# A change to a kernel

A Trainium2 kernel in raw Bass. Each change is traced through the code before it is run; then its result is given, and at the end why.

## The inputs

From the reference program:

~~~python
kernel_name = 'mk_adaln_d2_jaxref_r8_0104d7'
~~~

The reference program's inputs, by name, type and shape:

~~~text
L0_attn_x: float32 [8, 512, 128]
L0_attn_Wqkv: float32 [128, 384]
L0_attn_Wproj: float32 [128, 128]
L0_attn_bproj: float32 [128]
L0_attn_alpha: float32 [16]
L0_attn_beta: float32 [16]
L0_attn_gamma: float32 [16]
L0_attn_A: float32 [4, 16, 16]
L0_attn_Wphi1: float32 [4, 16, 8]
L0_attn_bphi1: float32 [4, 8]
L0_attn_Wphi2: float32 [4, 8, 2]
L0_attn_bphi2: float32 [4, 2]
L0_attn_Wpsi1: float32 [4, 16, 16]
L0_attn_bpsi1: float32 [4, 16]
L0_attn_ln_g: float32 [4, 16]
L0_attn_ln_b: float32 [4, 16]
L0_attn_Wpsi2: float32 [4, 16, 2]
L0_attn_bpsi2: float32 [4, 2]
L0_attn_mixing: float32 [4]
L0_attn_temp_scale: float32 []
L0_ffn_router_kernel_DE: float32 [128, 8]
L0_ffn_kernel_gating_EDF: float32 [8, 128, 256]
L0_ffn_kernel_up_EDF: float32 [8, 128, 256]
L0_ffn_kernel_down_EFD: float32 [8, 256, 128]
L0_c: float32 [8, 128]
L0_wmod: float32 [128, 768]
L1_attn_w_qkv: float32 [384, 128]
L1_attn_w_out: float32 [128, 128]
L1_attn_b_out: float32 [128]
L1_ffn_router_w: float32 [32, 128]
L1_ffn_router_bias: float32 [32]
L1_ffn_gate_w: float32 [32, 128, 128]
L1_ffn_up_w: float32 [32, 128, 128]
L1_ffn_down_w: float32 [32, 128, 128]
L1_ffn_sgate_w: float32 [512, 128]
L1_ffn_sup_w: float32 [512, 128]
L1_ffn_sdown_w: float32 [128, 512]
L1_c: float32 [8, 128]
L1_wmod: float32 [128, 768]
~~~

## The kernel

This version passes the check below. Parts that the changes do not touch are left out, as marked.

~~~python
from contextlib import ExitStack
import concourse.bass as bass
from concourse import mybir
F32 = mybir.dt.float32
F32R = mybir.dt.float32r
U32 = mybir.dt.uint32
ALU = mybir.AluOpType
ACT = mybir.ActivationFunctionType
AX = mybir.AxisListType
P = 128
NH = 16
HD = P // NH
HG = 4
NG = NH // HG
TOK = 512
NT = TOK // P
TEMPERATURE = 0.72
EPS = 1e-5
EXPERTS = [8, 32]
PER_EXPERT = [2, 1]
SHARED = [0, 4]
TOPK = [2, 4]
CHUNKS = [EXPERTS[l] * PER_EXPERT[l] + SHARED[l] for l in range(2)]
SHIFT_ROWS = 2
COPY0 = 8
M_SA, M_CA, M_GA, M_GAB, M_SB, M_CB, M_GB, M_PER = 0, 1, 2, 3, 4, 5, 6, 7
M_VAL = 14
M_COLS = 16
GT = NT * HG
NS = NG * GT
TLAG = GT + 6
PV_LAG = [2, 3]
P_TILES = 8
KZ_SLOTS = 3
Q_SLOT = [0, 1, 2, 0]
CHUNK_STEP = [4, 2]
CHUNK0 = 16
LAGS = [{"gate": 0, "silu": 1, "wide": 1, "weigh": 2, "up": 2, "hidden": 3, "down": 5},
        {"gate": 0, "silu": 1, "wide": 1, "weigh": 2, "up": 1, "hidden": 2, "down": 3}]
LAST_SLOT = 97
X_KINDS = ("mean1", "centre1", "var1", "rstd1", "norm1", "h_hi", "h_lo", "route_mm", "route1", "route2", "route3",
           "route4", "route5", "route_exp", "route_exp2", "w_tr", "w_hi", "w_lo", "gate", "silu", "wide", "weigh", "up", "hidden",
           "down", "result")
C_ID, C_ONES = 0, 128
C_LOQ, C_LOK, C_LOS, C_LOW, C_ONE2 = 256, 257, 258, 259, 260
C_HEAD = 264
C_RQ, C_RK = 280, 296
C_RT = 312
C_BM = 440
C_IOTA = 504
C_SEL = 536
C_COLS = 568
K_WQ, K_WK, K_P1, K_P2, K_A, K_PS1, K_PS2 = 0, 128, 256, 288, 296, 360, 424
K_BP1, K_BP2, K_BS1, K_G, K_B, K_BS2, K_MIX, K_TEMP, K_GAMMA = 432, 433, 434, 435, 436, 437, 438, 439, 440
K_BO = 441
K_C = 443
K_COLS = 459
A_Q, A_K, A_V, A_O, A_COLS = 0, 512, 1024, 1152, 1280
def kernel_body(nc, xT, attw, alpha, beta, modw, consts, kaw, ffg, ffu, ffd0, ffg1, ffu1, ffd1,
                                 router0, router1, rbias, outT):
    NB = xT.shape[0]
    ctx = ExitStack()
    with ctx:
        def sb(name, shape, dt=F32):
            return ctx.enter_context(nc.sbuf_tensor(name, shape, dt))
        def sem(name):
            return ctx.enter_context(nc.semaphore(name))
        x1T = nc.dram_tensor("x1T", [NB, P, TOK], F32, kind="Internal").ap()
        ps = ctx.enter_context(nc.psum_tensor("ps", [P, 8, TOK], F32))
        B_S = [[0, 1], [0]]
        B_ST, B_PV, B_MISC, B_ACC = 2, 4, 5, 7
        B_G, B_U = [6, 1], [6, 6]
        cst = sb("cst", [P, C_COLS])
        ident = cst[:, C_ID:C_ID + P]
        ones = cst[:, C_ONES:C_ONES + P]
        selr = sb("selr", [P, 32], F32R)
        aw = sb("aw", [P, A_COLS])
        bet = sb("bet", [P, NH])
        rw = [sb(f"rw{l}", [P, EXPERTS[l]]) for l in range(2)]
        rb = sb("rb", [P, EXPERTS[1]])
        MC = max(CHUNKS)
        whi = sb("whi", [P, 2, MC, P], F32R)
        wlo = sb("wlo", [P, 2, MC, P], F32R)
        wdn = sb("wdn", [P, MC, P])
# ... lines 85 to 92 left out
        kd = sb("kd", [P, 2, NB, NH])
        xn = sb("xn", [P, TOK])
        xa = sb("xa", [P, TOK])
        xe = sb("xe", [P, TOK])
        xc = sb("xc", [P, TOK])
        sq = sb("sq", [P, TOK])
        h = sb("h", [P, TOK])
        hhi = sb("hhi", [P, TOK], F32R)
        hlo = sb("hlo", [P, TOK], F32R)
        wst = sb("wst", [P, TOK], F32R)
        ebuf = sb("ebuf", [P, 4, TOK])
        sil, hid = ebuf[:, 0:2, :], ebuf[:, 2:4, :]
        h1 = ebuf[:, 3, :]
        pr = sb("pr", [P, P_TILES, TOK])
        stage = pr[:, :, :].rearrange("p a c -> p (a c)")
        alph = stage[:, 3 * TOK:4 * TOK]
# ... lines 109 to 126 left out
        r2 = sb("r2", [P, NT])
# ... lines 128 to 132 left out
        wd = sb("wd", [P, NT, P])
        c_in = sem("c_in")
        w_in = sem("w_in")
        g_in = sem("g_in")
# ... lines 137 to 139 left out
        pdve = sem("pdve")
# ... lines 141 to 152 left out
        N_CONST = 9
# ... lines 154 to 156 left out
        D_HM, D_KD, D_QK, D_AX, D_PS, D_SQ, D_LNG, D_TERM, D_ALL = (
            PRE["hm"], PRE["kd"], PRE["qk"], PRE["ax"], PRE["psi"], PRE["sq"], PRE["lng"], PRE["term"], PRE["all"])
        def sems(l):
            names = ("xn_in xa_in x_out mbnr mbar mbxr mom0 cent0 sqd0 logv0 rstd0 norm0 hr0 "
                     "mom1 cent1 sqd1 logv1 rstd1 norm1 hr1 stk_mm stk_t stk_r kzr s_mm s_red "
                     "sh_b sh_c sh_mm sh_t sh_r sh_q st_mm p_r pv o_c o_tr o_rc o_n a_tr a_ev proj xa1 xa2 "
                     "hhir hlor rt_mm rt_d rt_e w_c w_tr w_t w_r wb g_mm u_mm sil_r a_r t_r h_r dn xf").split()
            if l == 1:
                names += ["sq_p", "y_p", "ln_p", "e_r", "l_r"]
            return {n: sem(f"{n}{l}") for n in names}
        S = [sems(0), sems(1)]
        wsp = sem("wsp")
        wspd = sem("wspd")
        wstg = [sem(f"wstg{n}") for n in range(4)]
        ffw = [(ffg, ffu, ffd0), (ffg1, ffu1, ffd1)]
        PIECE = 4
        def pieces(l):
            return [(m, c0, min(PIECE, CHUNKS[l] - c0)) for m in range(2) for c0 in range(0, CHUNKS[l], PIECE)]
        def split_count(l, n):
            return l * len(pieces(0)) + n
        def staged(n):
            return ebuf[:, n % 4, :]
        srcx = [xT, x1T]
        dstx = [x1T, outT]
        STK = [("k", 0), ("q", 0), ("v", 0)] + [(w, t) for t in range(1, NG) for w in "kq"]
        STK_K = [STK.index(("k", t)) for t in range(NG)]
        STK_Q = [STK.index(("q", t)) for t in range(NG)]
        SPLITS = [n for n, (w, _) in enumerate(STK) if w != "v"]
        def at(b, per, k):
            reg, off = b
            return off * per + k if reg is None else reg * per + (off * per + k)
        def index(b):
            reg, off = b
            return off if reg is None else reg + off
        def is_batch(b, k):
            return b[0] is None and b[1] == k
        def wait(eng, semaphore, value):
            if not isinstance(value, int) or value > 0:
                eng.wait_ge(semaphore, value)
        def slots(l, attention, experts, following, weights):
            EC, NCH, STEP = EXPERTS[l] * PER_EXPERT[l], CHUNKS[l], CHUNK_STEP[l]
            for g in range(LAST_SLOT + 1):
                chunk = {kind: (g - CHUNK0 - lag) // STEP for kind, lag in LAGS[l].items()
                         if experts and g >= CHUNK0 + lag and (g - CHUNK0 - lag) % STEP == 0
                         and (g - CHUNK0 - lag) // STEP < NCH}
                u = g - TLAG
                if attention:
                    for t in range(NG):
                        if t >= 1 and g == GT * t - 9:
                            yield "k_hi", t
                        if t >= 1 and g == GT * t - 7:
                            yield "q_hi", t
                        if g == GT * t + 19:
# ... lines 210 to 212 left out
                    if g == 95:
                        yield "a_copy", 0
                if following and g in (87, 89):
                    yield "k_hi" if g == 87 else "q_hi", 0
                if experts and g == 17:
                    yield "w_hi", 0
                if "silu" in chunk:
                    yield "silu", chunk["silu"]
                if attention:
                    if l == 1 and 1 <= u <= NS:
                        yield "cubic", u - 1
                    if g < NS:
                        yield "score", g
                    if 0 <= u < NS:
                        yield "turned", u
                    if l == 1 and u >= 3 and u % 2 and (u - 3) // 2 < NS // 2:
                        yield "recip", (u - 3) // 2
                if weights and g >= 3 and (g - 3) % 4 == 0 and (g - 3) // 4 < len(pieces(l)):
                    yield "split", (g - 3) // 4
                if "weigh" in chunk and chunk["weigh"] < EC:
                    yield "weigh", chunk["weigh"]
                if "hidden" in chunk:
                    yield "hidden", chunk["hidden"]
                v = u - 5 - l
                if attention and v >= 0 and v % 4 == 0 and v // 4 < NG * NT:
                    yield "pv", v // 4
# ... lines 239 to 256 left out
                        yield "k_lo" if g == 87 else "q_lo", 0
                    if g == 93:
                        yield "v_copy", 0
                if experts:
                    for slot, kind in ((1, "centre1"), (5, "rstd1"), (6, "norm1"), (7, "h_hi"), (8, "h_lo"),
                                       (11, "route1"), (12, "route_exp"), (12, "route2"), (13, "route3"),
                                       (14, "route4"), (15, "route_exp2"), (15, "route5"), (17, "w_lo"),
                                       (CHUNK0 + STEP * (NCH - 1) + LAGS[l]["down"] + 2, "result")):
                        if g == slot:
                            yield kind, 0
                if attention and g == 97:
                    yield "add", 0
                if attention:
                    for t in range(NG):
                        if t >= 1 and g == GT * t - 10:
                            yield "k_mm", t
                        if t >= 1 and g == GT * t - 8:
                            yield "q_mm", t
                        if g == GT * t + 18:
# ... lines 276 to 284 left out
                        if g == slot:
                            yield kind, 0
                if experts:
                    for slot, kind in ((0, "mean1"), (4, "var1"), (10, "route_mm"), (16, "w_tr")):
                        if g == slot:
                            yield kind, 0
                if "wide" in chunk and chunk["wide"] < EC:
                    yield "wide", chunk["wide"]
                for kind in ("down", "gate", "up"):
                    if kind in chunk:
                        yield kind, chunk[kind]
        N_KINDS = ("mean0", "centre0", "var0", "rstd0", "norm0")
        def phases(eng, emit, before):
            def phase(l, attention, experts, following, weights=False):
                for kind, n in slots(l, attention, experts, following, weights):
                    first = n == 0 and kind in ("k_mm", "k_hi", "k_lo", "q_mm", "q_hi", "q_lo", "v_mm", "v_copy")
                    if first or kind in N_KINDS:
                        ln, b = following
                    elif kind in X_KINDS:
                        ln, b = l, experts
                    else:
                        ln, b = l, attention
                    emit(ln, kind, n, b)
            phase(0, None, None, (0, (None, 0)))
            for l in range(2):
                phase(l, (None, 0), None, (l, (None, 1)), True)
                before(l, (None, 1))
                with eng.Fori(1, NB - 1) as i:
                    before(l, (i, 0))
                    phase(l, (i, 0), (i, -1), (l, (i, 1)))
                before(l, (None, NB - 1))
                phase(l, (None, NB - 1), (None, NB - 2), None)
                phase(l, None, (None, NB - 1), (1, (None, 0)) if l == 0 else None)
        @block.sync
        def _(sp):
            sp.dma_start(cst[:, :], consts).then_inc(c_in, 16)
            sp.dma_start(kw, kaw).then_inc(c_in, 16)
            for l in range(2):
                sp.dma_start(stage[:, l * 768:(l + 1) * 768], modw[l]).then_inc(c_in, 16)
            sp.dma_start(aw[:, :], attw[0]).then_inc(c_in, 16)
            sp.dma_start(alph, alpha.partition_broadcast(P)).then_inc(c_in, 16)
            sp.dma_start(bet[:, :], beta.partition_broadcast(P)).then_inc(c_in, 16)
            sp.dma_start(rw[0][:, :], router0).then_inc(c_in, 16)
            sp.dma_start(rw[1][:, :], router1).then_inc(c_in, 16)
            sp.dma_start(rb[:, :], rbias.partition_broadcast(P)).then_inc(w_in, 16)
            sp.dma_start(xn[:, :], xT[0, :, :]).then_inc(px_in, 16)
            with sp.Fori(1, NB) as i:
                sp.wait_ge(lcent, i)
                sp.dma_start(xn[:, :], xT[i, :, :]).then_inc(px_in, 16)
            sp.wait_ge(lcent, NB)
            def load_next(l, b):
                wait(sp, S[l]["cent0"], at(b, 1, 0))
                if l == 1:
                    sp.wait_ge(S[0]["x_out"], at(b, 16, 16))
                    sp.wait_ge(S[0]["cent0"], NB)
                sp.dma_start(xn[:, :], srcx[l][index(b), :, :]).then_inc(S[l]["xn_in"], 16)
            def load_attention(l, b):
                wait(sp, S[l]["xa1"], at(b, 1, 0))
                if l == 1:
                    sp.wait_ge(S[0]["x_out"], at(b, 16, 16))
                    sp.wait_ge(S[0]["xa1"], NB)
                sp.dma_start(xa[:, :], srcx[l][index(b), :, :]).then_inc(S[l]["xa_in"], 16)
            def store(l, b):
                sp.wait_ge(S[l]["xf"], at(b, 1, 1))
                sp.dma_start(dstx[l][index(b), :, :], xe[:, :]).then_inc(S[l]["x_out"], 16)
            load_next(0, (None, 0))
            for l in range(2):
                s = S[l]
                if l == 0:
                    sp.wait_ge(pdve, D_ALL)
                load_attention(l, (None, 0))
                load_next(l, (None, 1))
                if l == 1:
                    sp.wait_ge(S[0]["dn"], NB * CHUNKS[0])
                    sp.wait_ge(S[0]["h_r"], NB * CHUNKS[0])
                for n, (m, c0, k) in enumerate(pieces(l)):
                    if n >= 4:
                        sp.wait_ge(wsp, split_count(l, n - 3))
                        sp.wait_ge(wspd, split_count(l, n - 3))
                    sp.dma_start(staged(n), ffw[l][m][:, c0 * P:(c0 + k) * P]).then_inc(wstg[n % 4], 16)
                    if n == 3:
                        sp.dma_start(wdn[:, 0:CHUNKS[l], :].rearrange("p a b -> p (a b)"), ffw[l][2]).then_inc(g_in, 16)
                with sp.Fori(1, NB - 1) as i:
                    load_attention(l, (i, 0))
                    load_next(l, (i, 1))
                    store(l, (i, -1))
                load_attention(l, (None, NB - 1))
                store(l, (None, NB - 2))
                if l == 0:
                    sp.wait_ge(s["proj"], NB)
                    sp.dma_start(aw[:, :], attw[1]).then_inc(w_in, 16)
                    load_next(1, (None, 0))
                store(l, (None, NB - 1))
                sp.wait_ge(s["x_out"], NB * 16)
        @block.gpsimd
        def _(pool):
            s0 = nc.gpsimd.memset(kz[:, :, :, :].bitcast(F32).rearrange("p a b c -> p (a b c)"), 0.0)
            s0.then_inc(zero_p, 1)
            nc.gpsimd.memset(vx[:, :, :, :], 0.0).then_inc(zero_p, 1)
            pool.wait_ge(zero_p, 2)
            nc.gpsimd.memset(vx[:, :, :, HD:HD + 1], 1.0).then_inc(ones_set, 1)
            nc.gpsimd.memset(shc[:, :, :], 0.0).then_inc(ones_set, 1)
            nc.gpsimd.memset(wd[:, :, :], 0.0).then_inc(ones_set, 1)
            def emit(l, kind, n, b):
                s = S[l]
                if kind == "k_lo":
                    wait(pool, s["sh_q"], at(b, 4, max(n - 1, 0)))
                    pool.wait_ge(s["stk_r"], at(b, 9, STK_K[n] + 1))
                    wait(pool, s["st_mm"], at(b, NS, GT if n == KZ_SLOTS else 0))
                    pool.nop(nofuse=True)
                    for j in range(HG):
                        q = slice(32 * j, 32 * j + 32)
                        nc.gpsimd.tensor_copy(kz[q, n % KZ_SLOTS, j, :], kst[q, n % 2, :]).then_inc(s["kzr"], 1)
                elif kind == "shift_lo":
                    pool.wait_ge(s["kzr"], at(b, 16, 4 * min(n + 2, NG)))
                    pool.wait_ge(s["sh_r"], at(b, 4, n + 1))
                    q = Q_SLOT[n]
                    nc.gpsimd.tensor_tensor(qst[:, q, :], qst[:, q, :].bitcast(F32), shr[:, :].bitcast(F32),
                                            ALU.add).then_inc(s["sh_q"], 1)
            phases(pool, emit, lambda l, b: None)
        @block.tensor
        def _(pe):
            mm = nc.tensor.matmul
            pe.wait_ge(c_in, 16 * N_CONST)
            pe.wait_ge(pact, ACT_SILU)
            for l in range(2):
# ... lines 411 to 414 left out
            def moments(i):
                pe.wait_ge(px_in, i * 16 + 16)
                wait(pe, lcent, i)
                mm(ps[:, 6, :], ones, xn[:, :], start=True, stop=True).then_inc(lmean, 1)
                pe.wait_ge(lsq, i + 1)
                wait(pe, llog, i)
                mm(ps[:, 7, :], ones, sq[:, :], start=True, stop=True).then_inc(lvar, 1)
            moments(0)
            with pe.Fori(1, NB) as i:
                moments(i)
            pe.wait_ge(pdve, D_HM)
            mm(ps[:, 1, 0:NB], kw[:, K_WQ:K_WQ + P], hsum[:, :], start=True, stop=True)
            mm(ps[:, 1, NB:2 * NB], kw[:, K_WK:K_WK + P], hsum[:, :], start=True, stop=True).then_inc(ppe, 1)
            pe.wait_ge(pdve, D_KD)
            for n, c in enumerate((C_RQ, C_RK)):
                last = mm(ps[0:16, 2, 0:P], cst[:, c:c + 16], kd[:, n, :, :].rearrange("p a b -> p (a b)"),
                          start=(n == 0), stop=(n == 1))
            last.then_inc(ppe, 1)
            pe.wait_ge(pdve, D_QK)
            mm(ps[0:32, 3, 0:P], kw[0:16, K_P1:K_P1 + 32], kt[0:16, 0, :], start=True, stop=True).then_inc(ppe, 1)
            mm(ps[0:64, 4, 0:P], kw[0:16, K_A:K_A + 64], kt[0:16, 0, :], start=True, stop=True).then_inc(ppe, 1)
            pe.wait_ge(pdve, D_AX)
            mm(ps[0:64, 5, 0:P], kw[0:64, K_PS1:K_PS1 + 64], kt[0:64, 1, :], start=True, stop=True).then_inc(ppe, 1)
# ... lines 438 to 449 left out
            def take(semaphore, value):
                wait(pe, *misc)
                misc[:] = [semaphore, value]
            def emit(l, kind, n, b):
                s = S[l]
                E, NCH = EXPERTS[l], CHUNKS[l]
                EC = E * PER_EXPERT[l]
# ... lines 457 to 527 left out
                elif kind == "proj":
                    take(s["xa1"], at(b, 1, 1))
                    mm(m, aw[:, A_O:A_O + P], o[:, :], start=True, stop=True).then_inc(s["proj"], 1)
                elif kind == "route_mm":
                    pe.wait_ge(s["hr1"], at(b, 1, 1))
                    take(s["rt_d"], at(b, RT_N[l], 1))
                    for q in range(NT):
                        last = mm(m[:, q * E:(q + 1) * E], h1[:, q * P:(q + 1) * P], rw[l][:, :],
                                  start=True, stop=True)
                    last.then_inc(s["rt_mm"], 1)
                elif kind == "w_tr":
                    pe.wait_ge(s["w_c"], at(b, 1, 1))
                    take(s["w_r"], at(b, 1, 1))
                    for q in range(NT):
                        last = nc.tensor.transpose(m[:, q * P:(q + 1) * P], wd[:, q, :], ident)
                    last.then_inc(s["w_tr"], 1)
                elif kind == "wide":
                    if n == 0:
                        pe.wait_ge(s["w_r"], at(b, 1, 1))
                    take(s["t_r"], at(b, EC, n + 1))
                    e = n // PER_EXPERT[l]
                    mm(m, selr[:, e:e + 1].to_broadcast([P, P]), wst[:, :], start=True, stop=True)\
                        .then_inc(s["wb"], 1)
                elif kind in ("gate", "up"):
                    g = kind == "gate"
                    if g and n == 0:
                        pe.wait_ge(s["hhir"], at(b, 1, 1))
                        pe.wait_ge(s["hlor"], at(b, 1, 1))
                    if l == 0 and not g:
                        pe.wait_ge(s["a_r"], at(b, NCH, n + 1))
                    elif n >= 1:
                        pe.wait_ge(s["a_r" if l == 1 and g else "h_r"], at(b, NCH, n))
                    bank = ps[:, B_G[l] if g else B_U[l], :]
                    w = 0 if g else 1
                    mm(bank, wlo[:, w, n, :], hhi[:, :], start=True, stop=False)
                    mm(bank, whi[:, w, n, :], hlo[:, :], start=False, stop=False)
                    mm(bank, whi[:, w, n, :], hhi[:, :], start=False, stop=True).then_inc(s["g_mm" if g else "u_mm"], 1)
                elif kind == "down":
                    pe.wait_ge(s["h_r"], at(b, NCH, n + 1))
                    mm(ps[:, B_ACC, :], wdn[:, n, :], hid[:, n % 2, :], start=(n == 0), stop=(n == NCH - 1))\
                        .then_inc(s["dn"], 1)
            def before(l, b):
                misc[:] = [S[l]["xa1"], at(b, 1, 0)]
                if is_batch(b, 1):
                    pe.wait_ge(wsp, split_count(l, len(pieces(l))))
                    pe.wait_ge(wspd, split_count(l, len(pieces(l))))
                    pe.wait_ge(g_in, 16 * (l + 1))
            pe.wait_ge(pdve, D_ALL)
            phases(pe, emit, before)
        @block.scalar
        def _(act):
# ... lines 579 to 606 left out
            def emit(l, kind, n, b):
                s = S[l]
                E, NCH = EXPERTS[l], CHUNKS[l]
# ... lines 610 to 647 left out
                elif kind == "sums":
# ... lines 649 to 651 left out
                    else:
                        wait(act, s["proj"], at(b, 1, 0))
                    nc.scalar.activation(o[:, :], ps[:, B_PV, :], ACT.Copy).then_inc(s["o_c"], 1)
                elif kind == "a_copy":
                    act.wait_ge(s["a_tr"], at(b, 1, 1))
# ... lines 657 to 660 left out
                    else:
                        nc.scalar.activation(o[:, :], m, ACT.Copy).then_inc(s["a_ev"], 1)
                elif kind == "split":
                    w, c0, k = pieces(l)[n]
                    act.wait_ge(wstg[n % 4], 16 * (split_count(l, n) // 4) + 16)
                    nc.scalar.activation(whi[:, w, c0:c0 + k, :].rearrange("p a b -> p (a b)"), staged(n),
                                         ACT.Copy).then_inc(wsp, 1)
                elif kind == "h_hi":
                    act.wait_ge(s["norm1"], at(b, 1, 1))
                    act.wait_ge(s["mbxr"], at(b, 1, 1))
                    o0 = l * M_PER + M_SB
                    nc.scalar.activation(hhi[:, :], xc[:, :], ACT.Identity, scale=mbx[:, o0 + 1:o0 + 2],
                                         bias=mbx[:, o0:o0 + 1]).then_inc(s["hhir"], 1)
                elif kind == "route_exp" or (kind == "route_exp2" and l == 0):
                    act.wait_ge(s["rt_d"], at(b, RT_N[l], RT_EXP if kind == "route_exp" else RT_EXP2))
                    nc.scalar.activation(ex[:, :, 0:E], lg[:, :, 0:E], ACT.Exp).then_inc(s["rt_e"], 1)
                elif kind == "w_hi":
                    act.wait_ge(s["w_tr"], at(b, 1, 1))
                    nc.scalar.activation(wst[:, :], m, ACT.Copy, scale=cst[:, C_LOW:C_LOW + 1]).then_inc(s["w_t"], 1)
                elif kind == "gate":
                    act.wait_ge(s["g_mm"], at(b, NCH, n + 1))
                    if n >= 2:
                        act.wait_ge(s["h_r"], at(b, NCH, n - 1))
                    v = sil[:, n % 2, :]
                    if l == 0:
                        nc.scalar.activation(v, ps[:, B_G[l], :], ACT.Tanh, scale=0.5).then_inc(s["sil_r"], 1)
                    else:
                        nc.scalar.activation(v, ps[:, B_G[l], :], ACT.Exp, scale=-1.0).then_inc(s["e_r"], 1)
                        act.wait_ge(s["e_r"], at(b, NCH, n + 1))
                        nc.scalar.activation(v, v, ACT.Ln, bias=1.0).then_inc(s["l_r"], 1)
                        act.wait_ge(s["l_r"], at(b, NCH, n + 1))
                        nc.scalar.activation(v, v, ACT.Exp, scale=-1.0).then_inc(s["sil_r"], 1)
            act.wait_ge(pdve, D_ALL)
            phases(act, emit, lambda l, b: None)
        @block.vector
        def _(dve):
            ve = nc.vector
            count = [0]
            def link(ins, name=None):
                count[0] += 1
                ins.then_inc(pdve, 1)
                dve.wait_ge(pdve, count[0])
                if name:
                    assert PRE[name] == count[0], (name, count[0])
            dve.wait_ge(c_in, 16 * N_CONST)
            link(ve.tensor_copy(selr[:, :], cst[:, C_SEL:C_SEL + 32]))
            link(ve.scalar_tensor_tensor(out=aw[:, A_Q:A_Q + 512], in0=aw[:, A_Q:A_Q + 512],
                                         scalar=float(HD) ** -0.5 / TEMPERATURE, in1=alph,
                                         op0=ALU.mult, op1=ALU.mult))
            dve.wait_ge(pact, ACT_ABS)
            for l in range(2):
                mp = ps[:, 0, l * 6 * NB:(l + 1) * 6 * NB].rearrange("p (a b) -> p b a", a=6)
# ... lines 713 to 723 left out
            def normed(i):
                dve.wait_ge(lmean, i + 1)
                wait(dve, lh, 2 * i)
                ve.tensor_tensor(xc[:, :], xn[:, :], ps[:, 6, :], ALU.subtract).then_inc(lcent, 1)
                ve.tensor_copy(mba[:, 0:M_VAL], modb[:, bass.ds(i, 1), 0:M_VAL].rearrange("p a b -> p (a b)")).then_inc(lh, 1)
                dve.wait_ge(lcent, i + 1)
                dve.wait_ge(lrs, i + 1)
                ve.tensor_tensor(xc[:, :], xc[:, :], sq[:, :], ALU.mult).then_inc(lnorm, 1)
                dve.wait_ge(lnorm, i + 1)
                dve.wait_ge(lh, 2 * i + 1)
# ... lines 734 to 741 left out
            link(ve.tensor_scalar(hsum[:, :], hsum[:, :], 1.0 / TOK, None, ALU.mult), "hm")
# ... lines 743 to 749 left out
            link(ve.tensor_copy(kt[0:16, 0, :], ps[0:16, 2, 0:P]), "qk")
            dve.wait_ge(ppe, PE_AX)
            link(ve.tensor_copy(kt[0:64, 1, :], ps[0:64, 4, 0:P]), "ax")
            dve.wait_ge(ppe, PE_PS)
            link(ve.tensor_scalar(kt[0:64, 2, :], ps[0:64, 5, 0:P], kw[0:64, K_BS1:K_BS1 + 1], None, ALU.add), "psi")
            dve.wait_ge(ppe, PE_MU)
            link(ve.tensor_tensor(kt[0:64, 3, :], kt[0:64, 2, :], ps[0:64, 4, 0:P], ALU.subtract))
            link(ve.tensor_tensor(kt[0:64, 4, :], kt[0:64, 3, :], kt[0:64, 3, :], ALU.mult), "sq")
# ... lines 758 to 775 left out
            def rt(s, l, b, step, ins):
                ins.then_inc(s["rt_d"], 1)
                dve.wait_ge(s["rt_d"], at(b, RT_N[l], step))
            def emit(l, kind, n, b):
                s = S[l]
                E, NCH = EXPERTS[l], CHUNKS[l]
                EC = E * PER_EXPERT[l]
                m = ps[:, B_MISC, :]
                def bc(t):
                    return t.unsqueeze(2).to_broadcast([P, NT, E])
                le, ee, re, me = lg[:, :, 0:E], ex[:, :, 0:E], rsc[:, :, 0:E], msk[:, :, 0:E]
                K = TOPK[l]
# ... lines 788 to 816 left out
                    ve.tensor_tensor(hlo[:, :], h1, hhi[:, :].bitcast(F32), ALU.subtract).then_inc(s["hlor"], 1)
# ... lines 818 to 928 left out
                elif kind == "route5":
                    if l == 0:
                        dve.wait_ge(s["rt_e"], at(b, 2, 2))
                        rt(s, l, b, 13, ve.tensor_tensor(re, ee, me, ALU.mult))
                    rt(s, l, b, 14 - l, ve.tensor_reduce(r1[:, :], re, AX.X, ALU.add))
                    if l == 0:
                        rt(s, l, b, 15, ve.tensor_scalar(r1[:, :], r1[:, :], 2.0, None, ALU.mult))
                    else:
                        rt(s, l, b, 14, ve.tensor_scalar(r1[:, :], r1[:, :], 1e-12, None, ALU.max))
                    rt(s, l, b, RT_N[l], ve.reciprocal(r2[:, :], r1[:, :]))
                    for r in range(2):
                        last = ve.tensor_tensor(wd[:, :, 32 * r:32 * r + E], re, bc(r2[:, :]), ALU.mult)
                    last.then_inc(s["w_c"], 1)
                elif kind == "w_lo":
                    dve.wait_ge(s["w_t"], at(b, 1, 1))
                    ve.tensor_tensor(wst[:, :], m, wst[:, :].bitcast(F32), ALU.subtract).then_inc(s["w_r"], 1)
                elif kind == "silu":
                    dve.wait_ge(s["sil_r"], at(b, NCH, n + 1))
                    v = sil[:, n % 2, :]
                    if l == 0:
                        ve.scalar_tensor_tensor(out=v, in0=v, scalar=1.0, in1=ps[:, B_G[l], :], op0=ALU.add,
                                                op1=ALU.mult).then_inc(s["a_r"], 1)
                    else:
                        ve.tensor_tensor(v, v, ps[:, B_G[l], :], ALU.mult).then_inc(s["a_r"], 1)
                elif kind == "weigh":
                    v = sil[:, n % 2, :]
                    dve.wait_ge(s["a_r"], at(b, NCH, n + 1))
                    dve.wait_ge(s["wb"], at(b, EC, n + 1))
                    ve.tensor_tensor(v, v, m, ALU.mult).then_inc(s["t_r"], 1)
                elif kind == "hidden":
                    v = sil[:, n % 2, :]
                    if n < EC:
                        dve.wait_ge(s["t_r"], at(b, EC, n + 1))
                    else:
                        dve.wait_ge(s["a_r"], at(b, NCH, n + 1))
                    dve.wait_ge(s["u_mm"], at(b, NCH, n + 1))
                    if n >= 2:
                        dve.wait_ge(s["dn"], at(b, NCH, n - 1))
                    ve.tensor_tensor(hid[:, n % 2, :], v, ps[:, B_U[l], :], ALU.mult).then_inc(s["h_r"], 1)
                elif kind == "result":
                    dve.wait_ge(s["dn"], at(b, NCH, NCH))
                    g0 = l * M_PER + M_GB
                    ve.scalar_tensor_tensor(out=xe[:, :], in0=ps[:, B_ACC, :], scalar=mbx[:, g0:g0 + 1],
                                            in1=xe[:, :], op0=ALU.mult, op1=ALU.add).then_inc(s["xf"], 1)
            phases(dve, emit, lambda l, b: None)
RT_N = [16, 15]
RT_EXP = 3
RT_EXP2 = 12
PRE = {"hm": 25, "kd": 27, "qk": 28, "ax": 29, "psi": 30, "sq": 32, "lng": 34, "term": 37, "all": 40}
def layouts(np, d):
    z = {}
    x = d["L0_attn_x"]
    z["xT"] = x.transpose(0, 2, 1)
    def stack(w):
        s = np.zeros((P, NG, HG, 32), np.float32)
        v = w.reshape(P, NG, HG, HD)
        for r in range(3):
            s[:, :, :, COPY0 + HD * r:COPY0 + HD * (r + 1)] = v
        return s.reshape(P, 512)
# ... lines 988 to 1020 left out
    T = 4
# ... lines 1022 to 1053 left out
def kernel(**inputs):
# ... lines 1055 to 1061 left out
    for name, v in z.items():
        v = _np.ascontiguousarray(v)
        arrays[f"in_{name}"] = v
        args[name] = nc.dram_tensor(f"in_{name}", v.shape, _mybir.dt.from_np(v.dtype), kind="ExternalInput").ap()
    out = nc.dram_tensor("out_T", z["xT"].shape, _mybir.dt.float32, kind="ExternalOutput").ap()
# ... lines 1067 to 1070 left out
~~~

## The check

Each version is built for the chip and then run in the instruction-level simulator with its race detector on. The run must end, and the outputs must be finite and agree with the reference within bounds. A version can fail by a data race, a semaphore race, a deadlock, NaN or inf, wrong values, a read of memory that it has not written, or a refusal by the build. The simulator fills memory that was never written with NaN and refuses most reads of bytes that still belong to an earlier tile.

## Change 1, to the kernel above

~~~diff
--- before.py
+++ after.py
@@ -35,11 +35,11 @@
 Q_SLOT = [0, 1, 2, 0]
 CHUNK_STEP = [4, 2]
 CHUNK0 = 16
-LAGS = [{"gate": 0, "silu": 1, "wide": 1, "weigh": 2, "up": 2, "hidden": 3, "down": 5},
-        {"gate": 0, "silu": 1, "wide": 1, "weigh": 2, "up": 1, "hidden": 2, "down": 3}]
+LAGS = [{"spread": 0, "gate": 0, "silu": 1, "weigh": 1, "up": 2, "hidden": 3, "down": 5},
+        {"spread": 0, "gate": 0, "silu": 1, "weigh": 1, "up": 2, "hidden": 3, "down": 4}]
 LAST_SLOT = 97
 X_KINDS = ("mean1", "centre1", "var1", "rstd1", "norm1", "h_hi", "h_lo", "route_mm", "route1", "route2", "route3",
-           "route4", "route5", "route_exp", "route_exp2", "w_tr", "w_hi", "w_lo", "gate", "silu", "wide", "weigh", "up", "hidden",
+           "route4", "route5", "route_exp", "route_exp2", "w_tr", "w_hi", "spread", "gate", "silu", "weigh", "up", "hidden",
            "down", "result")
 C_ID, C_ONES = 0, 128
 C_LOQ, C_LOK, C_LOS, C_LOW, C_ONE2 = 256, 257, 258, 259, 260
@@ -65,6 +65,7 @@
             return ctx.enter_context(nc.sbuf_tensor(name, shape, dt))
         def sem(name):
             return ctx.enter_context(nc.semaphore(name))
+        w_rows = nc.dram_tensor("w_rows", [2, NB, max(EXPERTS), TOK], F32, kind="Internal").ap()
         x1T = nc.dram_tensor("x1T", [NB, P, TOK], F32, kind="Internal").ap()
         ps = ctx.enter_context(nc.psum_tensor("ps", [P, 8, TOK], F32))
         B_S = [[0, 1], [0]]
@@ -73,7 +74,6 @@
         cst = sb("cst", [P, C_COLS])
         ident = cst[:, C_ID:C_ID + P]
         ones = cst[:, C_ONES:C_ONES + P]
-        selr = sb("selr", [P, 32], F32R)
         aw = sb("aw", [P, A_COLS])
         bet = sb("bet", [P, NH])
         rw = [sb(f"rw{l}", [P, EXPERTS[l]]) for l in range(2)]
@@ -99,7 +99,8 @@
         h = sb("h", [P, TOK])
         hhi = sb("hhi", [P, TOK], F32R)
         hlo = sb("hlo", [P, TOK], F32R)
-        wst = sb("wst", [P, TOK], F32R)
+        wt = sb("wt", [32, TOK])
+        wbr = sb("wbr", [P, 2, TOK])
         ebuf = sb("ebuf", [P, 4, TOK])
         sil, hid = ebuf[:, 0:2, :], ebuf[:, 2:4, :]
         h1 = ebuf[:, 3, :]
@@ -160,13 +161,14 @@
             names = ("xn_in xa_in x_out mbnr mbar mbxr mom0 cent0 sqd0 logv0 rstd0 norm0 hr0 "
                      "mom1 cent1 sqd1 logv1 rstd1 norm1 hr1 stk_mm stk_t stk_r kzr s_mm s_red "
                      "sh_b sh_c sh_mm sh_t sh_r sh_q st_mm p_r pv o_c o_tr o_rc o_n a_tr a_ev proj xa1 xa2 "
-                     "hhir hlor rt_mm rt_d rt_e w_c w_tr w_t w_r wb g_mm u_mm sil_r a_r t_r h_r dn xf").split()
+                     "hhir hlor rt_mm rt_d rt_e w_c w_tr w_r w_out g_mm u_mm sil_r a_r t_r h_r dn xf").split()
             if l == 1:
                 names += ["sq_p", "y_p", "ln_p", "e_r", "l_r"]
             return {n: sem(f"{n}{l}") for n in names}
         S = [sems(0), sems(1)]
         wsp = sem("wsp")
         wspd = sem("wspd")
+        wb_in = [sem(f"wb_in{n}") for n in range(2)]
         wstg = [sem(f"wstg{n}") for n in range(4)]
         ffw = [(ffg, ffu, ffd0), (ffg1, ffu1, ffd1)]
         PIECE = 4
@@ -200,6 +202,10 @@
                          if experts and g >= CHUNK0 + lag and (g - CHUNK0 - lag) % STEP == 0
                          and (g - CHUNK0 - lag) // STEP < NCH}
                 u = g - TLAG
+                if attention and g == 0:
+                    yield "load_attention", 0
+                if following and g == (40 if attention or experts else 0):
+                    yield "load_next", 0
                 if attention:
                     for t in range(NG):
                         if t >= 1 and g == GT * t - 9:
@@ -216,8 +222,6 @@
                     yield "k_hi" if g == 87 else "q_hi", 0
                 if experts and g == 17:
                     yield "w_hi", 0
-                if "silu" in chunk:
-                    yield "silu", chunk["silu"]
                 if attention:
                     if l == 1 and 1 <= u <= NS:
                         yield "cubic", u - 1
@@ -229,6 +233,8 @@
                         yield "recip", (u - 3) // 2
                 if weights and g >= 3 and (g - 3) % 4 == 0 and (g - 3) // 4 < len(pieces(l)):
                     yield "split", (g - 3) // 4
+                if "silu" in chunk:
+                    yield "silu", chunk["silu"]
                 if "weigh" in chunk and chunk["weigh"] < EC:
                     yield "weigh", chunk["weigh"]
                 if "hidden" in chunk:
@@ -260,12 +266,17 @@
                 if experts:
                     for slot, kind in ((1, "centre1"), (5, "rstd1"), (6, "norm1"), (7, "h_hi"), (8, "h_lo"),
                                        (11, "route1"), (12, "route_exp"), (12, "route2"), (13, "route3"),
-                                       (14, "route4"), (15, "route_exp2"), (15, "route5"), (17, "w_lo"),
+                                       (14, "route4"), (15, "route_exp2"), (15, "route5"),
                                        (CHUNK0 + STEP * (NCH - 1) + LAGS[l]["down"] + 2, "result")):
                         if g == slot:
                             yield kind, 0
                 if attention and g == 97:
                     yield "add", 0
+                if "spread" in chunk and chunk["spread"] < EC and chunk["spread"] % PER_EXPERT[l] == 0:
+                    yield "spread", chunk["spread"] // PER_EXPERT[l]
+                for kind in ("down", "gate", "up"):
+                    if kind in chunk:
+                        yield kind, chunk[kind]
                 if attention:
                     for t in range(NG):
                         if t >= 1 and g == GT * t - 10:
@@ -288,12 +299,7 @@
                     for slot, kind in ((0, "mean1"), (4, "var1"), (10, "route_mm"), (16, "w_tr")):
                         if g == slot:
                             yield kind, 0
-                if "wide" in chunk and chunk["wide"] < EC:
-                    yield "wide", chunk["wide"]
-                for kind in ("down", "gate", "up"):
-                    if kind in chunk:
-                        yield kind, chunk[kind]
-        N_KINDS = ("mean0", "centre0", "var0", "rstd0", "norm0")
+        N_KINDS = ("load_next", "mean0", "centre0", "var0", "rstd0", "norm0")
         def phases(eng, emit, before):
             def phase(l, attention, experts, following, weights=False):
                 for kind, n in slots(l, attention, experts, following, weights):
@@ -332,6 +338,14 @@
                 sp.wait_ge(lcent, i)
                 sp.dma_start(xn[:, :], xT[i, :, :]).then_inc(px_in, 16)
             sp.wait_ge(lcent, NB)
+            def route(l, b):
+                sp.wait_ge(S[l]["w_r"], at(b, 1, 1))
+                sp.dma_start(w_rows[l, index(b), 0:EXPERTS[l], :], wt[0:EXPERTS[l], :]).then_inc(S[l]["w_out"], 16)
+                sp.wait_ge(S[l]["w_out"], at(b, 16, 16))
+            def spread(l, b, e):
+                if e >= 2:
+                    sp.wait_ge(S[l]["t_r"], at(b, EXPERTS[l] * PER_EXPERT[l], (e - 1) * PER_EXPERT[l]))
+                sp.dma_start(wbr[:, e % 2, :], w_rows[l, index(b), e, :].partition_broadcast(P))                    .then_inc(wb_in[e % 2], 16)
             def load_next(l, b):
                 wait(sp, S[l]["cent0"], at(b, 1, 0))
                 if l == 1:
@@ -347,35 +361,36 @@
             def store(l, b):
                 sp.wait_ge(S[l]["xf"], at(b, 1, 1))
                 sp.dma_start(dstx[l][index(b), :, :], xe[:, :]).then_inc(S[l]["x_out"], 16)
-            load_next(0, (None, 0))
-            for l in range(2):
-                s = S[l]
-                if l == 0:
-                    sp.wait_ge(pdve, D_ALL)
-                load_attention(l, (None, 0))
-                load_next(l, (None, 1))
-                if l == 1:
-                    sp.wait_ge(S[0]["dn"], NB * CHUNKS[0])
-                    sp.wait_ge(S[0]["h_r"], NB * CHUNKS[0])
-                for n, (m, c0, k) in enumerate(pieces(l)):
+            def emit(l, kind, n, b):
+                if kind == "load_next":
+                    load_next(l, b)
+                elif kind == "load_attention":
+                    if l == 0 and is_batch(b, 0):
+                        sp.wait_ge(pdve, D_ALL)
+                    load_attention(l, b)
+                elif kind == "w_hi":
+                    route(l, b)
+                elif kind == "spread":
+                    spread(l, b, n)
+                elif kind == "result":
+                    store(l, b)
+                elif kind == "split":
+                    if n == 0:
+                        if l == 1:
+                            sp.wait_ge(S[0]["dn"], NB * CHUNKS[0])
+                            sp.wait_ge(S[0]["h_r"], NB * CHUNKS[0])
+                        sp.dma_start(wdn[:, 0:CHUNKS[l], :].rearrange("p a b -> p (a b)"), ffw[l][2])                            .then_inc(g_in, 16)
+                    w, c0, k = pieces(l)[n]
                     if n >= 4:
                         sp.wait_ge(wsp, split_count(l, n - 3))
                         sp.wait_ge(wspd, split_count(l, n - 3))
-                    sp.dma_start(staged(n), ffw[l][m][:, c0 * P:(c0 + k) * P]).then_inc(wstg[n % 4], 16)
-                    if n == 3:
-                        sp.dma_start(wdn[:, 0:CHUNKS[l], :].rearrange("p a b -> p (a b)"), ffw[l][2]).then_inc(g_in, 16)
-                with sp.Fori(1, NB - 1) as i:
-                    load_attention(l, (i, 0))
-                    load_next(l, (i, 1))
-                    store(l, (i, -1))
-                load_attention(l, (None, NB - 1))
-                store(l, (None, NB - 2))
-                if l == 0:
-                    sp.wait_ge(s["proj"], NB)
+                    sp.dma_start(staged(n), ffw[l][w][:, c0 * P:(c0 + k) * P]).then_inc(wstg[n % 4], 16)
+                elif kind == "add" and l == 0 and is_batch(b, NB - 1):
+                    sp.wait_ge(S[0]["proj"], NB)
                     sp.dma_start(aw[:, :], attw[1]).then_inc(w_in, 16)
-                    load_next(1, (None, 0))
-                store(l, (None, NB - 1))
-                sp.wait_ge(s["x_out"], NB * 16)
+            phases(sp, emit, lambda l, b: None)
+            for l in range(2):
+                sp.wait_ge(S[l]["x_out"], NB * 16)
         @block.gpsimd
         def _(pool):
             s0 = nc.gpsimd.memset(kz[:, :, :, :].bitcast(F32).rearrange("p a b c -> p (a b c)"), 0.0)
@@ -385,23 +400,43 @@
             nc.gpsimd.memset(vx[:, :, :, HD:HD + 1], 1.0).then_inc(ones_set, 1)
             nc.gpsimd.memset(shc[:, :, :], 0.0).then_inc(ones_set, 1)
             nc.gpsimd.memset(wd[:, :, :], 0.0).then_inc(ones_set, 1)
+            full = [None, 0]
+            quad = [None, 0]
+            def after(last):
+                if last[0] is not None:
+                    pool.wait_ge(*last)
+                    last[0] = None
             def emit(l, kind, n, b):
                 s = S[l]
                 if kind == "k_lo":
-                    wait(pool, s["sh_q"], at(b, 4, max(n - 1, 0)))
+                    after(full)
                     pool.wait_ge(s["stk_r"], at(b, 9, STK_K[n] + 1))
                     wait(pool, s["st_mm"], at(b, NS, GT if n == KZ_SLOTS else 0))
                     pool.nop(nofuse=True)
                     for j in range(HG):
                         q = slice(32 * j, 32 * j + 32)
                         nc.gpsimd.tensor_copy(kz[q, n % KZ_SLOTS, j, :], kst[q, n % 2, :]).then_inc(s["kzr"], 1)
+                    quad[:] = [s["kzr"], at(b, 16, 4 * n + 4)]
                 elif kind == "shift_lo":
-                    pool.wait_ge(s["kzr"], at(b, 16, 4 * min(n + 2, NG)))
+                    after(quad)
                     pool.wait_ge(s["sh_r"], at(b, 4, n + 1))
                     q = Q_SLOT[n]
                     nc.gpsimd.tensor_tensor(qst[:, q, :], qst[:, q, :].bitcast(F32), shr[:, :].bitcast(F32),
                                             ALU.add).then_inc(s["sh_q"], 1)
-            phases(pool, emit, lambda l, b: None)
+                    full[:] = [s["sh_q"], at(b, 4, n + 1)]
+                elif kind == "weigh":
+                    EC = EXPERTS[l] * PER_EXPERT[l]
+                    after(quad)
+                    pool.wait_ge(s["a_r"], at(b, CHUNKS[l], n + 1))
+                    e = n // PER_EXPERT[l]
+                    pool.wait_ge(wb_in[e % 2], at(b, 8 * EXPERTS[l], 8 * NB * EXPERTS[0] * l + 16 * (e // 2) + 16))
+                    v = sil[:, n % 2, :]
+                    nc.gpsimd.tensor_tensor(v, v, wbr[:, e % 2, :], ALU.mult).then_inc(s["t_r"], 1)
+                    full[:] = [s["t_r"], at(b, EC, n + 1)]
+            def before(l, b):
+                full[0] = None
+                quad[:] = [S[l]["kzr"], at(b, 16, 4)]
+            phases(pool, emit, before)
         @block.tensor
         def _(pe):
             mm = nc.tensor.matmul
@@ -541,13 +576,6 @@
                     for q in range(NT):
                         last = nc.tensor.transpose(m[:, q * P:(q + 1) * P], wd[:, q, :], ident)
                     last.then_inc(s["w_tr"], 1)
-                elif kind == "wide":
-                    if n == 0:
-                        pe.wait_ge(s["w_r"], at(b, 1, 1))
-                    take(s["t_r"], at(b, EC, n + 1))
-                    e = n // PER_EXPERT[l]
-                    mm(m, selr[:, e:e + 1].to_broadcast([P, P]), wst[:, :], start=True, stop=True)\
-                        .then_inc(s["wb"], 1)
                 elif kind in ("gate", "up"):
                     g = kind == "gate"
                     if g and n == 0:
@@ -676,7 +704,7 @@
                     nc.scalar.activation(ex[:, :, 0:E], lg[:, :, 0:E], ACT.Exp).then_inc(s["rt_e"], 1)
                 elif kind == "w_hi":
                     act.wait_ge(s["w_tr"], at(b, 1, 1))
-                    nc.scalar.activation(wst[:, :], m, ACT.Copy, scale=cst[:, C_LOW:C_LOW + 1]).then_inc(s["w_t"], 1)
+                    nc.scalar.activation(wt[:, :], m[0:32, :], ACT.Copy).then_inc(s["w_r"], 1)
                 elif kind == "gate":
                     act.wait_ge(s["g_mm"], at(b, NCH, n + 1))
                     if n >= 2:
@@ -703,7 +731,6 @@
                 if name:
                     assert PRE[name] == count[0], (name, count[0])
             dve.wait_ge(c_in, 16 * N_CONST)
-            link(ve.tensor_copy(selr[:, :], cst[:, C_SEL:C_SEL + 32]))
             link(ve.scalar_tensor_tensor(out=aw[:, A_Q:A_Q + 512], in0=aw[:, A_Q:A_Q + 512],
                                          scalar=float(HD) ** -0.5 / TEMPERATURE, in1=alph,
                                          op0=ALU.mult, op1=ALU.mult))
@@ -936,12 +963,7 @@
                     else:
                         rt(s, l, b, 14, ve.tensor_scalar(r1[:, :], r1[:, :], 1e-12, None, ALU.max))
                     rt(s, l, b, RT_N[l], ve.reciprocal(r2[:, :], r1[:, :]))
-                    for r in range(2):
-                        last = ve.tensor_tensor(wd[:, :, 32 * r:32 * r + E], re, bc(r2[:, :]), ALU.mult)
-                    last.then_inc(s["w_c"], 1)
-                elif kind == "w_lo":
-                    dve.wait_ge(s["w_t"], at(b, 1, 1))
-                    ve.tensor_tensor(wst[:, :], m, wst[:, :].bitcast(F32), ALU.subtract).then_inc(s["w_r"], 1)
+                    ve.tensor_tensor(wd[:, :, 0:E], re, bc(r2[:, :]), ALU.mult).then_inc(s["w_c"], 1)
                 elif kind == "silu":
                     dve.wait_ge(s["sil_r"], at(b, NCH, n + 1))
                     v = sil[:, n % 2, :]
@@ -950,11 +972,6 @@
                                                 op1=ALU.mult).then_inc(s["a_r"], 1)
                     else:
                         ve.tensor_tensor(v, v, ps[:, B_G[l], :], ALU.mult).then_inc(s["a_r"], 1)
-                elif kind == "weigh":
-                    v = sil[:, n % 2, :]
-                    dve.wait_ge(s["a_r"], at(b, NCH, n + 1))
-                    dve.wait_ge(s["wb"], at(b, EC, n + 1))
-                    ve.tensor_tensor(v, v, m, ALU.mult).then_inc(s["t_r"], 1)
                 elif kind == "hidden":
                     v = sil[:, n % 2, :]
                     if n < EC:
@@ -974,7 +991,7 @@
 RT_N = [16, 15]
 RT_EXP = 3
 RT_EXP2 = 12
-PRE = {"hm": 25, "kd": 27, "qk": 28, "ax": 29, "psi": 30, "sq": 32, "lng": 34, "term": 37, "all": 40}
+PRE = {"hm": 24, "kd": 26, "qk": 27, "ax": 28, "psi": 29, "sq": 31, "lng": 33, "term": 36, "all": 39}
 def layouts(np, d):
     z = {}
     x = d["L0_attn_x"]
~~~

### Trace

1. The diff, hunk by hunk.
 - `LAGS`/`X_KINDS`: `wide` and `w_lo` go and `spread` arrives at lag 0. Weigh moves to lag 1. For l=1, up is 2, hidden 3 and down 4.
 - Buffers: DRAM `w_rows [2, NB, 32, TOK]`; `selr` and `wst` go; `wt [32, TOK]` and `wbr [P, 2, TOK]` arrive.
 - Semaphores: `w_t` and `wb` go; `w_out` and `wb_in[2]` arrive.
 - `slots`: `load_attention` at g=0, `load_next` at 40 or 0, `silu` later in the slot, and down/gate/up earlier in the PE part. `spread` sits before them.
 - SP: the hand-written load order becomes `phases(sp, emit, ...)`, with `route` on `w_hi` and `spread` on `spread`.
 - Pool: `full`/`quad` waits, and `weigh` on gpsimd.
 - PE: `wide` is removed. ACT: `w_hi` copies PSUM rows 0..31 to `wt`. DVE: `selr` copy, `w_lo` and `weigh` removed, and `wd` written only in 0:E.
 - `PRE` drops by one throughout.

2. PRE. One `link` (the `selr` copy) is removed ahead of "hm", and every constant falls by one: 25→24 up to 40→39. All readers use `D_*` names derived from `PRE`, so the counts match.

3. Buffer sizes. `selr` (128 B) and `wst` (2048 B) go; `wt` takes 2048 B and `wbr` 4096 B per partition. Growth is just under 4 KiB. The full sum cannot be formed from the printed lines.

4. PSUM bank 5. `take(s["w_r"], at(b,1,1))` at `w_tr` makes the next bank user wait for the ACT read `wt[:, :] <- m[0:32, :]`, which increments `w_r`. The removed `wide` and DVE `w_lo` were the only other readers in that chain. ACT may read PSUM and write SBUF. `wd` columns from E up stay zero from the memset for l=0, and l=1 writes 0:32. This closes.

5. Does Pool `weigh` use legal operands and counts? `sil` and `wbr` are both SBUF. `wb_in[e % 2]` gets E/2 DMAs of 16 per batch, which is 8E: 64 for l=0 and 256 for l=1. For l=0, e=0 at b=0 waits 16 and e=6 waits 64; b=1, e=0 waits 80. For l=1 the base is `8*NB*8`, matching NB batches of 64. `t_r` rises by 1 per chunk, and DVE `hidden` waits `t_r >= n+1`. The values agree.

6. Reuse of `wbr`. `spread` e≥2 waits `t_r >= b*EC + (e-1)*PER`. For l=0, e=2 waits 2, which covers chunks 0 and 1 of expert 0. For l=1, e=31 waits 30, covering expert 29. For e=0 and 1 of the next batch, SP has already passed `store`, which waits `xf`, and `xf` follows all `dn` and so all `t_r`. This reuse is ordered.

7. Pool handovers. `k_lo` sets `quad` to `16b+4n+4`, the next 128-partition op waits on it, and `k_lo` waits on `full` before its quadrant copies. `before` resets `quad` to `kzr >= 16b+4`, matching the four copies of tile 0 made in the phase before. No Python-held loop value survives past `before` for batch NB-1. No fault shows.

8. SP deadlock check, l=0. First phase: `load_next` at g=0. Phase (0, None): `load_attention` waits `D_ALL`, splits run at g=3,7,...,31, and `load_next` at 40 waits `cent0` 1. Split n=4 (g=19) waits `wsp` 1 from ACT at g=3. In l=1, split 0 waits `dn` and `h_r` at 16·NB, all earlier. The store for l=0 is at 16+60+5+2=83, and for l=1 at 16+70+4+2=92, both under 97. `aw` is loaded at "add" of batch NB-1 after `proj` NB. Nothing waits on a later item here.

9. Chunk order in l=1. Gate n is at 16+2n, hidden n at 19+2n, up n at 18+2n and down n at 20+2n. `up` n waits `h_r` n, from hidden n-1 at 17+2n. ACT gate n waits `h_r` n-1, from hidden n-2 at 15+2n. Hidden n waits `dn` n-1, from down n-2 at 16+2n. All of these come from earlier slots, so there is no cycle.

10. Does `route` come before the first `spread` on the SP stream? The chunk dict yields kind `spread` when `g >= CHUNK0 + lag` with lag 0 and `CHUNK0 = 16`. At g=16, `(16-16-0)//STEP = 0`, so `yield "spread", 0` happens in slot 16 in both layers. The write to DRAM hangs on `w_hi`, whose line is `if experts and g == 17: yield "w_hi", 0`. SP walks the slots in order, so it emits `spread(l, b, 0)` in slot 16 and `route(l, b)` in slot 17.

11. Does any wait inside `spread` save it? For e=0 the test `if e >= 2` is false, so no wait is emitted at all. The DMA `wbr[:, 0, :] <- w_rows[l, index(b), 0, :]` goes out at once. For batch 0 of layer 0, SP's last wait before it in that phase is the one in `load_attention(0, 1)`, since `load_next` is at 40. The transposed weights do not exist then, as PE emits `w_tr` in slot 16 and ACT copies in 17.

12. Is the later write ordered after that read? `route` waits only `S[l]["w_r"]`, from the ACT copy. That copy depends on `w_tr`, which depends on `w_c`; none of these depends on `wb_in[0]`. The wait `w_out >= 16(b+1)` comes after the write and orders only spreads e≥1. The Trainium skill's DMA page says that DMAs sharing a queue or engine get no ordering from it, and the completion semaphore is what orders them. The read of row 0 and the write of rows 0..7 of the same `w_rows` slab are therefore unordered.

13. Consequences beyond the race. Each batch has its own slab, so the early read finds bytes never written, NaN in the simulator. Pool `weigh` for expert 0 waits `wb_in[0] >= 16`, which this stale load satisfies, and would multiply `sil` by NaN. No hang arises, since SP proceeds to `route`.

14. Is `wt` overwritten too early? ACT `w_hi` of b+1 waits `w_tr`, which follows DVE `route5` of b+1. DVE has by then waited on `t_r` of b, which needs expert 1's spread issued after `w_out`. That path is ordered.

15. Weighing. One fault is certain on every schedule: spread 0 (slot 16) precedes route (slot 17), with no semaphore between the DRAM read and the DRAM write. It can appear as an unordered pair on `w_rows`, as an unwritten read, or as NaN in `sil`. The write conflicts as soon as `route` runs, and the NaN needs Pool's later multiply to become arithmetic. The race report is the most likely first sign, with NaN or an unwritten read next.

Verdict before the run: it fails with a data race (chance of passing: 4 in 100).

### Result

The version produced NaN or inf.

~~~text
NonfiniteError: w_rows has 65536 nan elements, 100%
~~~

## Trying a fix

Steps 10, 11 and 13 found this fault. `NonfiniteError` names `w_rows`; its 65536 elements are `P * TOK` = 128 * 512, the broadcast read of `spread` 0, all NaN because `route` has not written the row. SP must issue `route` before that read.

~~~diff
--- before.py
+++ after.py
@@ -369,7 +369,7 @@
                         sp.wait_ge(pdve, D_ALL)
                     load_attention(l, b)
-                elif kind == "w_hi":
-                    route(l, b)
                 elif kind == "spread":
+                    if n == 0:
+                        route(l, b)
                     spread(l, b, n)
                 elif kind == "result":
~~~

`route` now writes the slab and waits on `w_out` before any `spread` reads it. Its `w_r` wait depends on `route5`, `w_tr` and the ACT copy, none of which needs a later SP item among the printed lines, so no cycle appears. The `w_out` wait, carried on through the spreads and `t_r`, orders reuse of `wt`. The remaining risk is a fault the NaN hid, such as `load_next` in slot 40 against left-out consumers, or the space total. Chance of passing: 74 in 100.

The patched version passed the check.

The pass confirms the order: `route` and its `w_out` wait now precede spread 0 on SP. It does not exercise a chip, where the patched version was not run. This cures the fault and adds no more order than the data needs; every `spread` and Pool's `weigh` stay. A `"spread"` lag of 2 in both `LAGS` entries would also put the read after `route` in slot 17, though no run tested that.

## Why change 1 failed

The rule that decides the case is program order on SP, and that order comes from the code: a DMA that reads DRAM must be issued after the DMA that writes it, here with `route`'s full completion count waited for first. The Trainium skill's DMA page says the same of dependent DMAs. Before the change no such pair existed for the weights: they stayed in `wst`, and PE waited `w_r` at `wide` 0.

A chip would be harmed too (not run): expert 0 could be weighted with whatever bytes the slab held.

The trace in hindsight. Steps 10 to 12 reached the cause. Step 15 went wrong in ranking: "the NaN needs Pool's later multiply to become arithmetic", following step 13's NaN at Pool `weigh`. The message names `w_rows`, the source of the DMA, so the finiteness check stopped at the load itself. The printed order already showed that the read is issued before the conflicting write and finds its source unwritten. The race needs the later `route` DMA, so the NaN read should have ranked first.

The unordered read and write of step 12 is the same misordering seen from the write's side; no run reports it as a race. The patched version lacks it, since the `w_out` wait now precedes spread 0. Step 12 goes too far where it says that a shared queue or engine gives no ordering: within one ring, a later packet's write does come after an earlier packet's read. The pair is still unordered, because the two DMAs are spread differently, so bytes of row 0 may ride one engine in the read and another in the write, and nothing is ordered across engines.

Step 4 also misdescribes bank 5: `wide` wrote `m`, it did not read it, and the removed DVE `weigh` read `m` as well. Its conclusion is unaffected.

To carry over. When a change routes data through DRAM within a slot schedule, compute the slot of the first read and of the write from the constants. If the read is issued first from a fresh float32 slab, expect the unwritten-data NaN ahead of any race with the later write.
